# First raw-engine version of the layernorm, linear-attention and Hadamard feed-forward kernel: split-fp16 matmuls, weight preparation and a software-pipelined loop over eight chunks

A Trainium2 kernel in raw Bass, reviewed for correctness before it was run.

## The reference

~~~python
import numpy as np
import jax
import jax.numpy as jnp
def _softmax(x, axis=-1):
    return jax.nn.softmax(x, axis=axis)
def _gelu(x):
    return jax.nn.gelu(x, approximate=True)
def _silu(x):
    return jax.nn.silu(x)
def _sigmoid(x):
    return jax.nn.sigmoid(x)
def _layernorm(x, axis=-1, eps=1e-05):
    m = jnp.mean(x, axis=axis, keepdims=True)
    v = jnp.var(x, axis=axis, keepdims=True)
    return (x - m) / jnp.sqrt(v + eps)
def _scatter_add(tgt, idx, src, axis=0):
    return tgt.at[idx].add(src)
def _segment_sum(src, seg, n):
    return jax.ops.segment_sum(src, seg, n)
kernel_name = 'mk_recurrent_d1_jaxref_r4_6749d9'
def setup_inputs(seed: int=0):
    np.random.seed(seed)
    _w = jnp.asarray
    def _L0_attn_setup():
        import jax, jax.numpy as jnp
        import numpy as np
        D_MODEL = 512
        N_HEADS = 16
        HEAD_DIM = D_MODEL // N_HEADS
        SCALE = HEAD_DIM ** (-0.5)
        key = jax.random.key(seed)
        ks = jax.random.split(key, 9)
        B, L, D = (4, 1024, D_MODEL)
        s = 1.0 / np.sqrt(D)
        inp = {'x': jax.random.normal(ks[0], (B, L, D), dtype=jnp.float32)}
        inp['Wq'] = jax.random.normal(ks[1], (D, D), dtype=jnp.float32) * s
        inp['bq'] = jnp.zeros((D,), dtype=jnp.float32)
        inp['Wk'] = jax.random.normal(ks[2], (D, D), dtype=jnp.float32) * s
        inp['bk'] = jnp.zeros((D,), dtype=jnp.float32)
        inp['Wv'] = jax.random.normal(ks[3], (D, D), dtype=jnp.float32) * s
        inp['bv'] = jnp.zeros((D,), dtype=jnp.float32)
        inp['Wo'] = jax.random.normal(ks[4], (D, D), dtype=jnp.float32) * s
        inp['bo'] = jnp.zeros((D,), dtype=jnp.float32)
        return inp
    _L0_attn_in = _L0_attn_setup()
    def _L0_ffn_setup():
        import jax, jax.numpy as jnp
        import numpy as np
        HIDDEN = 512
        INTER = 2048
        SCALE = 64.0
        def fwht(x):
            orig_shape = x.shape
            n = orig_shape[-1]
            x = x.reshape(-1, n)
            h = 1
            while h < n:
                x = x.reshape(-1, n // (2 * h), 2, h)
                a, b = (x[:, :, 0, :], x[:, :, 1, :])
                x = jnp.stack([a + b, a - b], axis=2).reshape(-1, n)
                h *= 2
            return (x / jnp.sqrt(jnp.asarray(n, x.dtype))).reshape(orig_shape)
        key = jax.random.key(seed)
        ks = jax.random.split(key, 8)
        inp = jax.random.normal(ks[0], (4, 512, HIDDEN), dtype=jnp.float32)
        SU_ug = jnp.where(jax.random.bernoulli(ks[1], 0.5, (HIDDEN,)), 1.0, -1.0).astype(jnp.float32)
        SU_dp = jnp.where(jax.random.bernoulli(ks[2], 0.5, (INTER,)), 1.0, -1.0).astype(jnp.float32)
        Wscale_ug = jax.random.uniform(ks[3], (2 * INTER,), jnp.float32, 0.5, 1.5)
        Wscale_dp = jax.random.uniform(ks[4], (HIDDEN,), jnp.float32, 0.5, 1.5)
        W_up = jax.random.normal(ks[5], (INTER, HIDDEN), dtype=jnp.float32) * 0.02
        W_gate = jax.random.normal(ks[6], (INTER, HIDDEN), dtype=jnp.float32) * 0.02
        W_down = jax.random.normal(ks[7], (HIDDEN, INTER), dtype=jnp.float32) * 0.02
        return {'input': inp, 'SU_ug': SU_ug, 'SU_dp': SU_dp, 'Wscale_ug': Wscale_ug, 'Wscale_dp': Wscale_dp, 'W_up': W_up, 'W_gate': W_gate, 'W_down': W_down}
    _L0_ffn_in = _L0_ffn_setup()
    _d = {'L0_attn_x': _L0_attn_in['x'], 'L0_attn_Wq': _L0_attn_in['Wq'], 'L0_attn_bq': _L0_attn_in['bq'], 'L0_attn_Wk': _L0_attn_in['Wk'], 'L0_attn_bk': _L0_attn_in['bk'], 'L0_attn_Wv': _L0_attn_in['Wv'], 'L0_attn_bv': _L0_attn_in['bv'], 'L0_attn_Wo': _L0_attn_in['Wo'], 'L0_attn_bo': _L0_attn_in['bo'], 'L0_ffn_SU_ug': _L0_ffn_in['SU_ug'], 'L0_ffn_SU_dp': _L0_ffn_in['SU_dp'], 'L0_ffn_Wscale_ug': _L0_ffn_in['Wscale_ug'], 'L0_ffn_Wscale_dp': _L0_ffn_in['Wscale_dp'], 'L0_ffn_W_up': _L0_ffn_in['W_up'], 'L0_ffn_W_gate': _L0_ffn_in['W_gate'], 'L0_ffn_W_down': _L0_ffn_in['W_down']}
    _x0 = _d['L0_attn_x']
    _d['L0_attn_x'] = jax.random.normal(jax.random.fold_in(jax.random.key(seed), 1), (8, 512, 512), dtype=_x0.dtype)
    del _x0
    return _d
def reference(L0_attn_x, L0_attn_Wq, L0_attn_bq, L0_attn_Wk, L0_attn_bk, L0_attn_Wv, L0_attn_bv, L0_attn_Wo, L0_attn_bo, L0_ffn_SU_ug, L0_ffn_SU_dp, L0_ffn_Wscale_ug, L0_ffn_Wscale_dp, L0_ffn_W_up, L0_ffn_W_gate, L0_ffn_W_down):
    def _L0_attn_ref(x, Wq, bq, Wk, bk, Wv, bv, Wo, bo):
        import jax, jax.numpy as jnp
        import numpy as np
        D_MODEL = 512
        N_HEADS = 16
        HEAD_DIM = D_MODEL // N_HEADS
        SCALE = HEAD_DIM ** (-0.5)
        B, L, D = x.shape
        H, Hd = (N_HEADS, HEAD_DIM)
        q = jnp.einsum('bld,ed->ble', x, Wq) + bq
        k = jnp.einsum('bld,ed->ble', x, Wk) + bk
        v = jnp.einsum('bld,ed->ble', x, Wv) + bv
        phi_q = jax.nn.elu(q) + 1.0
        phi_k = jax.nn.elu(k) + 1.0
        phi_q = phi_q.reshape(B, L, H, Hd)
        phi_k = phi_k.reshape(B, L, H, Hd)
        v = v.reshape(B, L, H, Hd)
        kv_sum = jnp.cumsum(phi_k * v, axis=1)
        context = (phi_q * kv_sum).reshape(B, L, D) * SCALE
        return jnp.einsum('bld,ed->ble', context, Wo) + bo
    def _L0_ffn_ref(input, SU_ug, SU_dp, Wscale_ug, Wscale_dp, W_up, W_gate, W_down):
        import jax, jax.numpy as jnp
        import numpy as np
        HIDDEN = 512
        INTER = 2048
        SCALE = 64.0
        def fwht(x):
            orig_shape = x.shape
            n = orig_shape[-1]
            x = x.reshape(-1, n)
            h = 1
            while h < n:
                x = x.reshape(-1, n // (2 * h), 2, h)
                a, b = (x[:, :, 0, :], x[:, :, 1, :])
                x = jnp.stack([a + b, a - b], axis=2).reshape(-1, n)
                h *= 2
            return (x / jnp.sqrt(jnp.asarray(n, x.dtype))).reshape(orig_shape)
        n = SU_ug.shape[0]
        x = input.reshape(-1, n)
        x = fwht(x * SU_ug) / SCALE
        x_up = x @ W_up.T * (Wscale_ug[:INTER] * SCALE)
        x_gate = x @ W_gate.T * (Wscale_ug[INTER:] * SCALE)
        x = jax.nn.silu(x_gate) * x_up
        x = fwht(x * SU_dp) / SCALE
        x = x @ W_down.T * (Wscale_dp * SCALE)
        return x.reshape(input.shape)
    x = L0_attn_x
    xn = _layernorm(x, axis=-1)
    s = _L0_attn_ref(xn, L0_attn_Wq, L0_attn_bq, L0_attn_Wk, L0_attn_bk, L0_attn_Wv, L0_attn_bv, L0_attn_Wo, L0_attn_bo)
    g = _silu(_L0_ffn_ref(xn, L0_ffn_SU_ug, L0_ffn_SU_dp, L0_ffn_Wscale_ug, L0_ffn_Wscale_dp, L0_ffn_W_up, L0_ffn_W_gate, L0_ffn_W_down))
    x = x + s * g
    return x
_drawn_inputs = setup_inputs
def setup_inputs(seed=0):
    import zlib
    import numpy as np
    out = dict(_drawn_inputs(seed))
    spreads = {'L0_attn_bq': (0.0, 0.305),
     'L0_attn_bk': (0.0, 0.281),
     'L0_attn_bv': (0.0, 0.1),
     'L0_attn_bo': (0.0, 0.8)}
    factors = {}
    for name, (base, spread) in spreads.items():
        noise = np.random.default_rng([zlib.crc32(name.encode()), seed]).standard_normal(out[name].shape)
        drawn = base * np.exp(spread * noise) if base else spread * noise
        out[name] = jnp.asarray(drawn.astype(out[name].dtype))
    for name, factor in factors.items():
        out[name] = (out[name] * factor).astype(out[name].dtype)
    return out
~~~

## The kernel

A first version; none has passed the check yet.

The kernel folds both Hadamard transforms and the sign vectors into the feed-forward weights once. It then splits every weight and activation into a high and a low fp16 half, scaled by powers of two, so that three fp16 products stand in for one fp32 product. Each of the eight batches of 512 tokens is one chunk. Hand-placed counting semaphores order the five engines, and the next chunk's layernorm and transposes run under the current chunk's feed-forward.

~~~python
from contextlib import ExitStack
import concourse.bass as bass
from concourse import mybir
F32 = mybir.dt.float32
F16 = mybir.dt.float16
I32 = mybir.dt.int32
ALU = mybir.AluOpType
ACT = mybir.ActivationFunctionType
AX_X = mybir.AxisListType.X
REDUCE_MAX = bass.bass_isa.ReduceOp.max
P = 128
CHUNKS, T, D = 8, 512, 512
F = 2048
HEAD_DIM = D // 16
KB = D // P
TB = T // P
NI = F // P
BLOCKS = F // 512
EPS = 1e-5
X_SCALE = 1024.0
TOP = 14
TINY = 27
EXPONENT = 0x7F800000
BK, BV, BQ, SU_UG, SU_DP, WS_GATE, WS_UP = 0, 4, 8, 12, 16, 32, 48
VECS = 64
K, V, Q, O = range(4)
M_SU_UG, M_SU_DP, M_WS_DP, M_UG, M_DOWN, M_COEF = 4, 5, 6, 7, 7 + 2 * BLOCKS, 8 + 2 * BLOCKS
MAXIMA = M_COEF + 1
GATE, UP = 0, 1
HI, LO = 0, 1
def build(nc, x, wk_t, wv_t, wq_t, wo_t, gate_t, up_t, down_t, vecs, rows, ident_in, hada_in, out):
    with ExitStack() as ctx:
        def sb(name, shape, dt=F32):
            return ctx.enter_context(nc.sbuf_tensor(name, shape, dt))
        def sem(name):
            return ctx.enter_context(nc.semaphore(name))
        w_attn = sb("w_attn", [P, 4, 2, KB, D], F16)
        w_ug = sb("w_ug", [P, 2 * BLOCKS * KB * 512])
        w_down = sb("w_down", [P, NI * D])
        ug_raw = w_ug[:, :].rearrange("p (m b k n) -> p m b k n", m=2, b=BLOCKS, k=KB)
        ug = w_ug[:, :].bitcast(F16).rearrange("p (m b k s n) -> p m b k s n", m=2, b=BLOCKS, k=KB, s=2)
        down_raw = w_down[:, :].rearrange("p (k n) -> p k n", k=NI)
        down = w_down[:, :].bitcast(F16).rearrange("p (k s n) -> p k s n", k=NI, s=2)
        x_ln = sb("x_ln", [P, TB, D])
        x_res = sb("x_res", [P, TB, D])
        xt = sb("xt", [P, 2, KB, T], F16)
        e_k, r_k = sb("e_k", [P, T]), sb("r_k", [P, T])
        e_q, r_q = sb("e_q", [P, T]), sb("r_q", [P, T])
        v_sb = sb("v_sb", [P, T])
        ctx_f = sb("ctx_f", [P, KB, T])
        ctx_s = sb("ctx_s", [P, 2, KB, T], F16)
        scratch = sb("scratch", [P, 4096])
        silu = scratch[:, 0:1024].rearrange("p (r n) -> p r n", r=2)
        gate_g = scratch[:, 1024:2048].rearrange("p (r n) -> p r n", r=2)
        h_s = scratch[:, 2048:3072].bitcast(F16).rearrange("p (r s n) -> p r s n", r=2, s=2)
        h_f = scratch[:, 3072:3584]
        s_f = scratch[:, 3584:4096]
        fly = scratch[:, 0:2048]
        raw_o = scratch[:, 2048:4096].rearrange("p (k n) -> p k n", k=KB)
        raw_attn = [ctx_f[:, :, :],
                    ctx_s[:, :, :, :].rearrange("p s k n -> p (s k n)").bitcast(F32)
                    .rearrange("p (k n) -> p k n", k=KB),
                    x_res[:, :, :], raw_o]
        vec = sb("vec", [P, VECS])
        row = sb("row", [P, 2, D])
        bo_row, ws_dp_row = row[:, 0, :], row[:, 1, :]
        ident = sb("ident", [P, P])
        hada = sb("hada", [P, P])
        amax = sb("amax", [P, MAXIMA])
        amax_all = sb("amax_all", [P, MAXIMA])
        pw = sb("pw", [P, NI])
        s_attn, i_attn = sb("s_attn", [P, 4]), sb("i_attn", [P, 4])
        s_ug, i_ug = sb("s_ug", [P, 2 * BLOCKS]), sb("i_ug", [P, 2 * BLOCKS])
        coef_ug = sb("coef_ug", [P, 2 * BLOCKS, KB])
        bound = sb("bound", [P, NI])
        s_h, i_h = sb("s_h", [P, NI]), sb("i_h", [P, NI])
        gate_out = sb("gate_out", [P, NI])
        up_out = sb("up_out", [P, NI])
        coef_down = sb("coef_down", [P, NI])
        s_d, i_d = sb("s_d", [P, 1]), sb("i_d", [P, 1])
        su2 = sb("su2", [P, 1])
        stats = sb("stats", [P, TB, 6])
        mean_var = sb("mean_var", [P, TB, 2])
        var_eps, rstd = sb("var_eps", [P, TB]), sb("rstd", [P, TB])
        minus_half = sb("minus_half", [P, TB])
        ctx_max, ctx_max_all = sb("ctx_max", [P, KB + 1]), sb("ctx_max_all", [P, 1])
        s_c, i_c, o_out = sb("s_c", [P, 1]), sb("i_c", [P, 1]), sb("o_out", [P, 1])
        ring = [ctx.enter_context(nc.psum_tensor(f"ring{i}", [P, 512], F32)) for i in range(4)]
        down_ps = [ctx.enter_context(nc.psum_tensor(f"down{i}", [P, 512], F32)) for i in range(TB)]
        consts_loaded = sem("consts_loaded")
        attn_raw_loaded = [sem(f"attn_raw_loaded{m}") for m in range(4)]
        ug_raw_loaded = [sem(f"ug_raw_loaded{b}") for b in range(BLOCKS)]
        down_raw_loaded = sem("down_raw_loaded")
        x_ln_loaded, x_res_loaded, out_stored = sem("x_ln_loaded"), sem("x_res_loaded"), sem("out_stored")
        prep_step = sem("prep_step")
        dve_step = sem("dve_step")
        half_set = sem("half_set")
        max_ready, max_all_ready = sem("max_ready"), sem("max_all_ready")
        attn_hi, attn_split = sem("attn_hi"), sem("attn_split")
        flown = sem("flown")
        hada_done, ffn_hi, ffn_split = sem("hada_done"), sem("ffn_hi"), sem("ffn_split")
        coef_ready = sem("coef_ready")
        var_ready, rstd_ready = sem("var_ready"), sem("rstd_ready")
        xn_ready, xp_done, xt_hi, xt_ready = sem("xn_ready"), sem("xp_done"), sem("xt_hi"), sem("xt_ready")
        qkv_done = sem("qkv_done")
        k_evicted, v_evicted, q_evicted = sem("k_evicted"), sem("v_evicted"), sem("q_evicted")
        v_used, ctx_made = sem("v_used"), sem("ctx_made")
        ctx_max_ready, ctx_max_all_ready, ctx_split = sem("ctx_max_ready"), sem("ctx_max_all_ready"), sem("ctx_split")
        gate_done, up_done = sem("gate_done"), sem("up_done")
        silu_ready, up_read, h_ready, down_step = sem("silu_ready"), sem("up_read"), sem("h_ready"), sem("down_step")
        gate_ready = sem("gate_ready")
        o_done, o_read, out_ready = sem("o_done"), sem("o_read"), sem("out_ready")
        block = ctx.enter_context(nc.Block())
        def tokens(i):
            return x[i, :, :].rearrange("(t p) d -> p t d", p=P)
        @block.sync
        def _(sp):
            def load_x_ln(c):
                sp.dma_start(x_ln[:, :, :], tokens(c)).then_inc(x_ln_loaded, 16)
            def load_x_res(c):
                sp.dma_start(x_res[:, :, :], tokens(c)).then_inc(x_res_loaded, 16)
            def store(c):
                for t in range(TB):
                    sp.wait_ge(out_ready, 4 * c + t + 1)
                    sp.dma_start(out[c, t * P:(t + 1) * P, :], x_res[:, t, :]).then_inc(out_stored, 16)
                sp.wait_ge(out_stored, 64 * c + 64)
            load_x_ln(0)
            sp.dma_start(vec[:, :], vecs).then_inc(consts_loaded, 16)
            sp.dma_start(ident[:, :], ident_in).then_inc(consts_loaded, 16)
            for m, w in ((K, wk_t), (V, wv_t), (Q, wq_t)):
                sp.dma_start(raw_attn[m], w.rearrange("(k p) n -> p k n", p=P)).then_inc(attn_raw_loaded[m], 16)
            sp.dma_start(hada[:, :], hada_in).then_inc(consts_loaded, 16)
            sp.dma_start(row[:, :, :], rows.partition_broadcast(P)).then_inc(consts_loaded, 16)
            sp.dma_start(raw_attn[O], wo_t.rearrange("(k p) n -> p k n", p=P)).then_inc(attn_raw_loaded[O], 16)
            for b in range(BLOCKS):
                for m, w in ((GATE, gate_t), (UP, up_t)):
                    sp.dma_start(ug_raw[:, m, b, :, :],
                                 w[:, b * 512:(b + 1) * 512].rearrange("(k p) n -> p k n", p=P)) \
                        .then_inc(ug_raw_loaded[b], 16)
            sp.dma_start(down_raw, down_t.rearrange("(k p) n -> p k n", p=P)).then_inc(down_raw_loaded, 16)
            sp.wait_ge(attn_split, 12)
            load_x_res(0)
            sp.wait_ge(xp_done, 4)
            load_x_ln(1)
            with sp.Fori(0, CHUNKS - 2) as c:
                sp.wait_ge(xp_done, 4 * c + 8)
                load_x_ln(c + 2)
                store(c)
                load_x_res(c + 1)
            store(CHUNKS - 2)
            load_x_res(CHUNKS - 1)
            store(CHUNKS - 1)
        @block.gpsimd
        def _(pool):
            pool.memset(minus_half[:, :], -0.5).then_inc(half_set, 1)
            pool.wait_ge(half_set, 1)
            def rstd_of(n):
                pool.wait_ge(var_ready, n + 1)
                pool.tensor_tensor(rstd[:, :], var_eps[:, :], minus_half[:, :], ALU.pow).then_inc(rstd_ready, 1)
            def ctx_max_of(c):
                pool.wait_ge(ctx_max_ready, c + 1)
                pool.partition_all_reduce(ctx_max_all[:, :], ctx_max[:, KB:KB + 1], P, REDUCE_MAX) \
                    .then_inc(ctx_max_all_ready, 1)
            def weight_max(n, a, b):
                pool.wait_ge(max_ready, n + 1)
                pool.partition_all_reduce(amax_all[:, a:b], amax[:, a:b], P, REDUCE_MAX) \
                    .then_inc(max_all_ready, 1)
            rstd_of(0)
            weight_max(0, K, O)
            weight_max(1, O, M_UG)
            ctx_max_of(0)
            for b in range(BLOCKS):
                weight_max(2 + b, M_UG + 2 * b, M_UG + 2 * b + 2)
            weight_max(2 + BLOCKS, M_DOWN, MAXIMA)
            rstd_of(1)
            with pool.Fori(1, CHUNKS - 1) as c:
                ctx_max_of(c)
                rstd_of(c + 1)
            ctx_max_of(CHUNKS - 1)
        @block.scalar
        def _(act):
            def split_attn(m):
                for k in range(KB):
                    act.activation(w_attn[:, m, HI, k, :], raw_attn[m][:, k, :], ACT.Copy,
                                   scale=s_attn[:, m:m + 1]).then_inc(attn_hi, 1)
            def xt_high(c):
                for k in range(KB):
                    act.wait_ge(xp_done, 4 * c + k + 1)
                    act.activation(xt[:, HI, k, :], ring[k][:, :], ACT.Copy).then_inc(xt_hi, 1)
            def evict_qkv(c):
                for f in range(KB):
                    for j, m in enumerate((K, V, Q)):
                        n = 3 * f + j
                        bank = ring[n % 4]
                        act.wait_ge(qkv_done, 12 * c + n + 1)
                        unscale = i_attn[:, m:m + 1]
                        if m == V:
                            if not (isinstance(c, int) and c == 0 and f == 0):
                                act.wait_ge(v_used, 4 * c + f)
                            act.activation(v_sb[:, :], bank[:, :], ACT.Identity,
                                           bias=vec[:, BV + f:BV + f + 1], scale=unscale).then_inc(v_evicted, 1)
                            continue
                        e, r, b, done = (e_k, r_k, BK, k_evicted) if m == K else (e_q, r_q, BQ, q_evicted)
                        if not (isinstance(c, int) and c == 0 and f == 0):
                            act.wait_ge(ctx_made, 4 * c + f)
                        act.activation(e[:, :], bank[:, :], ACT.Exp, bias=vec[:, b + f:b + f + 1], scale=unscale)
                        act.activation(r[:, :], bank[:, :], ACT.Relu, bias=vec[:, b + f:b + f + 1],
                                       scale=unscale).then_inc(done, 1)
            def silu_gates(c):
                for i in range(NI):
                    act.wait_ge(gate_done, 16 * c + i + 1)
                    if not (isinstance(c, int) and c == 0 and i < 2):
                        act.wait_ge(up_read, 16 * c + i - 1)
                    act.activation(silu[:, i % 2, :], ring[(12 + 2 * i) % 4][:, :], ACT.Silu,
                                   scale=gate_out[:, i:i + 1]).then_inc(silu_ready, 1)
            def silu_outs(c):
                act.wait_ge(down_step, 16 * c + 16)
                for t in range(TB):
                    if not (isinstance(c, int) and c == 0 and t < 2):
                        act.wait_ge(out_ready, 4 * c + t - 1)
                    act.activation(gate_g[:, t % 2, :], down_ps[t][:, :], ACT.Silu,
                                   scale=i_d[:, 0:1]).then_inc(gate_ready, 1)
            for n, m in enumerate((K, V, Q)):
                act.wait_ge(coef_ready, 1)
                split_attn(m)
            xt_high(0)
            evict_qkv(0)
            act.wait_ge(coef_ready, 2)
            split_attn(O)
            n = 0
            for b in range(BLOCKS):
                act.wait_ge(coef_ready, 3 + b)
                for m in (GATE, UP):
                    for k in range(KB):
                        act.wait_ge(hada_done, n + 1)
                        act.activation(ug[:, m, b, k, HI, :], down_ps[n % 4][:, :], ACT.Copy,
                                       scale=coef_ug[:, 2 * b + m, k:k + 1]).then_inc(ffn_hi, 1)
                        n += 1
            act.wait_ge(coef_ready, 3 + BLOCKS)
            silu_gates(0)
            xt_high(1)
            silu_outs(0)
            with act.Fori(1, CHUNKS - 1) as c:
                evict_qkv(c)
                silu_gates(c)
                xt_high(c + 1)
                silu_outs(c)
            evict_qkv(CHUNKS - 1)
            silu_gates(CHUNKS - 1)
            silu_outs(CHUNKS - 1)
        @block.vector
        def _(dve):
            class Chain:
                def __init__(self, counter, base):
                    self.counter, self.base, self.n = counter, base, 0
                def after(self, ins):
                    self.n += 1
                    ins.then_inc(self.counter, 1)
                    dve.wait_ge(self.counter, self.base + self.n)
            prep = Chain(prep_step, 0)
            def pow2(chain, src, factor, scale, inverse):
                t = pw[:, 0:src.free_size()]
                chain.after(dve.tensor_scalar(t, src, factor, None, ALU.mult))
                chain.after(dve.tensor_scalar(t.bitcast(I32), t.bitcast(I32), EXPONENT, None, ALU.bitwise_and))
                chain.after(dve.tensor_scalar(inverse.bitcast(I32), t.bitcast(I32), float(TINY << 23),
                                              -float(TOP << 23), ALU.max, ALU.add))
                chain.after(dve.tensor_scalar(scale.bitcast(I32), inverse.bitcast(I32), -1.0,
                                              float(254 << 23), ALU.mult, ALU.add))
            def absmax(dst, src):
                return dve.tensor_reduce(dst, src, AX_X, ALU.max, apply_absolute_value=True)
            def flat(ap):
                return ap.rearrange("p k n -> p (k n)")
            def ln_stats(c, chain):
                dve.wait_ge(x_ln_loaded, 16 * c + 16)
                for t in range(TB):
                    last = dve.bn_stats(stats[:, t, :], x_ln[:, t, :])
                chain.after(last)
                for t in range(TB):
                    last = dve.bn_aggr(mean_var[:, t, :], stats[:, t, :])
                chain.after(last)
                dve.tensor_scalar(var_eps[:, :], mean_var[:, :, 1], EPS, None, ALU.add).then_inc(var_ready, 1)
            def ln_scale(c, chain):
                dve.wait_ge(rstd_ready, c + 1)
                chain.after(dve.tensor_scalar(rstd[:, :], rstd[:, :], X_SCALE, None, ALU.mult))
            def normalise(t):
                dve.tensor_scalar(x_ln[:, t, :], x_ln[:, t, :], mean_var[:, t, 0:1], rstd[:, t:t + 1],
                                  ALU.subtract, ALU.mult).then_inc(xn_ready, 1)
            def xt_low(c):
                for k in range(KB):
                    dve.wait_ge(xt_hi, 4 * c + k + 1)
                    dve.tensor_tensor(xt[:, LO, k, :], ring[k][:, :], xt[:, HI, k, :], ALU.subtract) \
                        .then_inc(xt_ready, 1)
            def attention(c, chain):
                for f in range(KB):
                    dve.wait_ge(k_evicted, 4 * c + f + 1)
                    chain.after(dve.scalar_tensor_tensor(e_k[:, :], e_k[:, :], 1.0, r_k[:, :], ALU.min, ALU.add))
                    dve.wait_ge(v_evicted, 4 * c + f + 1)
                    dve.tensor_tensor(e_k[:, :], e_k[:, :], v_sb[:, :], ALU.mult).then_inc(v_used, 1)
                    dve.wait_ge(v_used, 4 * c + f + 1)
                    dve.tensor_tensor_scan(r_k[:, :], e_k[:, :], e_k[:, :], 0.0, ALU.add, ALU.bypass)
                    dve.wait_ge(q_evicted, 4 * c + f + 1)
                    chain.after(dve.scalar_tensor_tensor(e_q[:, :], e_q[:, :], 1.0, r_q[:, :], ALU.min, ALU.add))
                    dve.tensor_tensor(ctx_f[:, f, :], e_q[:, :], r_k[:, :], ALU.mult).then_inc(ctx_made, 1)
                    dve.wait_ge(ctx_made, 4 * c + f + 1)
                    last = absmax(ctx_max[:, f:f + 1], ctx_f[:, f, :])
                chain.after(last)
                dve.tensor_reduce(ctx_max[:, KB:KB + 1], ctx_max[:, 0:KB], AX_X, ALU.max).then_inc(ctx_max_ready, 1)
            def ctx_scale(c, chain):
                dve.wait_ge(ctx_max_all_ready, c + 1)
                pow2(chain, ctx_max_all[:, 0:1], 1.0, s_c[:, :], i_c[:, :])
                chain.after(dve.tensor_scalar(o_out[:, :], i_c[:, :], i_attn[:, O:O + 1], HEAD_DIM ** -0.5,
                                              ALU.mult, ALU.mult))
            def split_ctx(f, chain):
                chain.after(dve.tensor_scalar(ctx_s[:, HI, f, :], ctx_f[:, f, :], s_c[:, 0:1], None, ALU.mult))
                dve.scalar_tensor_tensor(ctx_s[:, LO, f, :], ctx_f[:, f, :], s_c[:, 0:1], ctx_s[:, HI, f, :],
                                         ALU.mult, ALU.subtract).then_inc(ctx_split, 1)
            def hidden(c, i, chain):
                dve.wait_ge(silu_ready, 16 * c + i + 1)
                dve.wait_ge(up_done, 16 * c + i + 1)
                dve.scalar_tensor_tensor(h_f, ring[(13 + 2 * i) % 4][:, :], up_out[:, i:i + 1], silu[:, i % 2, :],
                                         ALU.mult, ALU.mult).then_inc(up_read, 1)
                dve.wait_ge(up_read, 16 * c + i + 1)
                if not (isinstance(c, int) and c == 0 and i < 2):
                    dve.wait_ge(down_step, 16 * c + i - 1)
                chain.after(dve.tensor_copy(h_s[:, i % 2, HI, :], h_f))
                dve.tensor_tensor(h_s[:, i % 2, LO, :], h_f, h_s[:, i % 2, HI, :], ALU.subtract).then_inc(h_ready, 1)
            def outputs(c, chain):
                for t in range(TB):
                    dve.wait_ge(o_done, 4 * c + t + 1)
                    dve.scalar_tensor_tensor(s_f, ring[t][:, :], o_out[:, 0:1], bo_row, ALU.mult, ALU.add) \
                        .then_inc(o_read, 1)
                    dve.wait_ge(o_read, 4 * c + t + 1)
                    dve.wait_ge(gate_ready, 4 * c + t + 1)
                    chain.after(dve.tensor_tensor(s_f, s_f, gate_g[:, t % 2, :], ALU.mult))
                    if t == 0:
                        dve.wait_ge(x_res_loaded, 16 * c + 16)
                    dve.tensor_tensor(x_res[:, t, :], x_res[:, t, :], s_f, ALU.add).then_inc(out_ready, 1)
            def feed_forward(c, chain, last):
                for i in range(NI):
                    hidden(c, i, chain)
                    if i == 1:
                        ctx_scale(c, chain)
                    if 2 <= i < 2 + KB:
                        split_ctx(i - 2, chain)
                    if not last and i == 6:
                        ln_stats(c + 1, chain)
                    if not last and i == 8:
                        ln_scale(c + 1, chain)
                    if not last and 9 <= i < 9 + TB:
                        normalise(i - 9)
                if not last:
                    xt_low(c + 1)
                outputs(c, chain)
            ln_stats(0, prep)
            for m in (K, V, Q):
                dve.wait_ge(attn_raw_loaded[m], 16)
                last = absmax(amax[:, m:m + 1], flat(raw_attn[m]))
            last.then_inc(max_ready, 1)
            ln_scale(0, prep)
            for t in range(TB):
                normalise(t)
            dve.wait_ge(max_all_ready, 1)
            pow2(prep, amax_all[:, K:O], 1.0, s_attn[:, K:O], i_attn[:, K:O])
            dve.tensor_scalar(i_attn[:, K:O], i_attn[:, K:O], 1.0 / X_SCALE, None, ALU.mult).then_inc(coef_ready, 1)
            def split_attn(n, m):
                for k in range(KB):
                    dve.wait_ge(attn_hi, 4 * n + k + 1)
                    dve.scalar_tensor_tensor(w_attn[:, m, LO, k, :], raw_attn[m][:, k, :], s_attn[:, m:m + 1],
                                             w_attn[:, m, HI, k, :], ALU.mult, ALU.subtract).then_inc(attn_split, 1)
            for n, m in enumerate((K, V, Q)):
                split_attn(n, m)
            xt_low(0)
            dve.wait_ge(consts_loaded, 64)
            dve.wait_ge(attn_raw_loaded[O], 16)
            absmax(amax[:, O:O + 1], flat(raw_attn[O]))
            absmax(amax[:, M_SU_UG:M_SU_UG + 1], vec[:, SU_UG:SU_UG + KB])
            absmax(amax[:, M_SU_DP:M_SU_DP + 1], vec[:, SU_DP:SU_DP + NI])
            absmax(amax[:, M_WS_DP:M_WS_DP + 1], ws_dp_row).then_inc(max_ready, 1)
            chain = Chain(dve_step, 0)
            attention(0, chain)
            dve.wait_ge(max_all_ready, 2)
            pow2(prep, amax_all[:, O:O + 1], 1.0, s_attn[:, O:O + 1], i_attn[:, O:O + 1])
            prep.after(dve.tensor_tensor(su2[:, :], amax_all[:, M_SU_UG:M_SU_UG + 1],
                                         amax_all[:, M_SU_UG:M_SU_UG + 1], ALU.mult))
            prep.after(dve.tensor_tensor(bound[:, :], vec[:, WS_GATE:WS_GATE + NI], vec[:, WS_UP:WS_UP + NI], ALU.mult))
            dve.tensor_scalar(bound[:, :], bound[:, :], su2[:, 0:1], float(D * D), ALU.mult, ALU.mult) \
                .then_inc(coef_ready, 1)
            split_attn(3, O)
            def butterfly(src, dst, half):
                a = src.rearrange("p (a two b) n -> p a two b n", two=2, b=half)
                d = dst.rearrange("p (a two b) n -> p a two b n", two=2, b=half)
                dve.tensor_tensor(d[:, :, 0], a[:, :, 0], a[:, :, 1], ALU.add)
                return dve.tensor_tensor(d[:, :, 1], a[:, :, 0], a[:, :, 1], ALU.subtract)
            fly_ug = fly.rearrange("p (k n) -> p k n", k=KB)
            fly_down = fly.rearrange("p (k n) -> p k n", k=NI)
            n = 0
            for b in range(BLOCKS):
                dve.wait_ge(ug_raw_loaded[b], 32)
                for m in (GATE, UP):
                    c0 = M_UG + 2 * b + m
                    last = absmax(amax[:, c0:c0 + 1], flat(ug_raw[:, m, b, :, :]))
                last.then_inc(max_ready, 1)
                for m in (GATE, UP):
                    prep.after(butterfly(ug_raw[:, m, b, :, :], fly_ug, 1))
                    butterfly(fly_ug, ug_raw[:, m, b, :, :], 2).then_inc(flown, 1)
                dve.wait_ge(max_all_ready, 3 + b)
                prep.after(dve.tensor_scalar(pw[:, 2:4], amax_all[:, M_UG + 2 * b:M_UG + 2 * b + 2],
                                             amax_all[:, M_SU_UG:M_SU_UG + 1], None, ALU.mult))
                pow2(prep, pw[:, 2:4], float(D), s_ug[:, 2 * b:2 * b + 2], i_ug[:, 2 * b:2 * b + 2])
                for m in (GATE, UP):
                    last = dve.tensor_scalar(coef_ug[:, 2 * b + m, :], vec[:, SU_UG:SU_UG + KB],
                                             s_ug[:, 2 * b + m:2 * b + m + 1], None, ALU.mult)
                last.then_inc(coef_ready, 1)
                dve.wait_ge(coef_ready, 3 + b)
                four = slice(4 * b, 4 * b + 4)
                prep.after(dve.tensor_scalar(bound[:, four], bound[:, four],
                                             amax_all[:, M_UG + 2 * b:M_UG + 2 * b + 1],
                                             amax_all[:, M_UG + 2 * b + 1:M_UG + 2 * b + 2], ALU.mult, ALU.mult))
                unscale = D ** -0.5 / X_SCALE
                dve.tensor_scalar(gate_out[:, four], vec[:, WS_GATE + 4 * b:WS_GATE + 4 * b + 4],
                                  i_ug[:, 2 * b:2 * b + 1], unscale, ALU.mult, ALU.mult)
                prep.after(dve.tensor_scalar(up_out[:, four], vec[:, WS_UP + 4 * b:WS_UP + 4 * b + 4],
                                             i_ug[:, 2 * b + 1:2 * b + 2], unscale, ALU.mult, ALU.mult))
                for m in (GATE, UP):
                    for k in range(KB):
                        dve.wait_ge(ffn_hi, n + 1)
                        dve.scalar_tensor_tensor(ug[:, m, b, k, LO, :], down_ps[n % 4][:, :],
                                                 coef_ug[:, 2 * b + m, k:k + 1], ug[:, m, b, k, HI, :],
                                                 ALU.mult, ALU.subtract).then_inc(ffn_split, 1)
                        n += 1
            pow2(prep, bound[:, :], 1.0, s_h[:, :], i_h[:, :])
            prep.after(dve.tensor_tensor(up_out[:, :], up_out[:, :], s_h[:, :], ALU.mult))
            prep.after(dve.tensor_tensor(coef_down[:, :], vec[:, SU_DP:SU_DP + NI], i_h[:, :], ALU.mult))
            absmax(amax[:, M_COEF:M_COEF + 1], coef_down[:, :])
            dve.wait_ge(down_raw_loaded, 16)
            absmax(amax[:, M_DOWN:M_DOWN + 1], w_down[:, :]).then_inc(max_ready, 1)
            for g in range(4):
                cols = down_raw[:, :, g * P:(g + 1) * P]
                for src, dst, half in ((cols, fly_down, 1), (fly_down, cols, 2), (cols, fly_down, 4)):
                    prep.after(butterfly(src, dst, half))
                last = butterfly(fly_down, cols, 8)
                if g < 3:
                    prep.after(last)
            last.then_inc(flown, 1)
            dve.wait_ge(max_all_ready, 3 + BLOCKS)
            prep.after(dve.tensor_tensor(pw[:, 4:5], amax_all[:, M_COEF:M_COEF + 1],
                                         amax_all[:, M_WS_DP:M_WS_DP + 1], ALU.mult))
            prep.after(dve.tensor_tensor(pw[:, 4:5], pw[:, 4:5], amax_all[:, M_DOWN:M_DOWN + 1], ALU.mult))
            pow2(prep, pw[:, 4:5], float(F), s_d[:, :], i_d[:, :])
            prep.after(dve.tensor_scalar(coef_down[:, :], coef_down[:, :], s_d[:, 0:1], None, ALU.mult))
            dve.tensor_scalar(i_d[:, :], i_d[:, :], F ** -0.5, None, ALU.mult).then_inc(coef_ready, 1)
            for k in range(NI):
                dve.wait_ge(hada_done, n + 1)
                prep.after(dve.scalar_tensor_tensor(h_f, down_ps[n % 4][:, :], coef_down[:, k:k + 1], ws_dp_row,
                                                    ALU.mult, ALU.mult))
                prep.after(dve.tensor_copy(down[:, k, HI, :], h_f))
                dve.tensor_tensor(down[:, k, LO, :], h_f, down[:, k, HI, :], ALU.subtract).then_inc(ffn_split, 1)
                n += 1
            feed_forward(0, chain, False)
            steps = chain.n
            with dve.Fori(1, CHUNKS - 1) as c:
                chain = Chain(dve_step, c * steps)
                attention(c, chain)
                feed_forward(c, chain, False)
                assert chain.n == steps
            chain = Chain(dve_step, (CHUNKS - 1) * steps)
            attention(CHUNKS - 1, chain)
            feed_forward(CHUNKS - 1, chain, True)
        @block.tensor
        def _(pe):
            def product(bank, pairs):
                for n, (lhs, rhs) in enumerate(pairs):
                    mm = pe.matmul(bank[:, :], lhs, rhs, start=(n == 0), stop=(n == len(pairs) - 1))
                return mm
            def transposes(c):
                pe.wait_ge(xn_ready, 4 * c + 4)
                for k in range(KB):
                    if not (isinstance(c, int) and c == 0):
                        if k % 2 == 0:
                            pe.wait_ge(silu_ready, 16 * c - 1 + k // 2)
                        else:
                            pe.wait_ge(up_read, 16 * c - 1 + k // 2)
                    for t in range(TB):
                        mm = pe.transpose(ring[k][:, t * P:(t + 1) * P], x_ln[:, t, k * P:(k + 1) * P], ident[:, :])
                    mm.then_inc(xp_done, 1)
            def qkv(c):
                pe.wait_ge(xt_ready, 4 * c + 4)
                for f in range(KB):
                    for j, m in enumerate((K, V, Q)):
                        n = 3 * f + j
                        if n < 4:
                            if not (isinstance(c, int) and c == 0):
                                pe.wait_ge(o_read, 4 * c - 4 + n + 1)
                        else:
                            before = (n - 4) // 3
                            pe.wait_ge((k_evicted, v_evicted, q_evicted)[(n - 4) % 3], 4 * c + before + 1)
                        if isinstance(c, int) and c == 0 and f == 0:
                            pe.wait_ge(attn_split, 4 * j + 4)
                        cols = slice(f * P, (f + 1) * P)
                        pairs = []
                        for k in range(KB):
                            w_hi, w_lo = w_attn[:, m, HI, k, cols], w_attn[:, m, LO, k, cols]
                            pairs += [(w_hi, xt[:, HI, k, :]), (w_hi, xt[:, LO, k, :]), (w_lo, xt[:, HI, k, :])]
                        product(ring[n % 4], pairs).then_inc(qkv_done, 1)
            def gate_or_up(c, i, m):
                n = 2 * i + m
                if n < 4:
                    pe.wait_ge((k_evicted, v_evicted, q_evicted)[(8 + n) % 3], 4 * c + (8 + n) // 3 + 1)
                else:
                    pe.wait_ge(silu_ready if m == GATE else up_read, 16 * c + i - 1)
                if isinstance(c, int) and c == 0 and i % 4 == 0:
                    pe.wait_ge(ffn_split, 8 * (i // 4) + 4 * m + 4)
                cols = slice(i % 4 * P, (i % 4 + 1) * P)
                pairs = []
                for k in range(KB):
                    w_hi, w_lo = ug[:, m, i // 4, k, HI, cols], ug[:, m, i // 4, k, LO, cols]
                    pairs += [(w_hi, xt[:, HI, k, :]), (w_hi, xt[:, LO, k, :]), (w_lo, xt[:, HI, k, :])]
                product(ring[(12 + n) % 4], pairs).then_inc(gate_done if m == GATE else up_done, 1)
            def down_product(c, i):
                if i == 0:
                    if isinstance(c, int) and c == 0:
                        pe.wait_ge(ffn_split, 2 * BLOCKS * KB + NI)
                    else:
                        pe.wait_ge(gate_ready, 4 * c)
                pe.wait_ge(h_ready, 16 * c + i + 1)
                for t in range(TB):
                    cols = slice(t * P, (t + 1) * P)
                    pairs = ((h_s[:, i % 2, HI, cols], down[:, i, HI, :]), (h_s[:, i % 2, HI, cols], down[:, i, LO, :]),
                             (h_s[:, i % 2, LO, cols], down[:, i, HI, :]))
                    for n, (lhs, rhs) in enumerate(pairs):
                        mm = pe.matmul(down_ps[t][:, :], lhs, rhs, start=(i == 0 and n == 0),
                                       stop=(i == NI - 1 and n == 2))
                mm.then_inc(down_step, 1)
            def out_product(c, last):
                pe.wait_ge(ctx_split, 4 * c + 4)
                if isinstance(c, int) and c == 0:
                    pe.wait_ge(attn_split, 16)
                for t in range(TB):
                    if not last:
                        pe.wait_ge(xt_ready, 4 * c + 4 + t + 1)
                    elif t % 2 == 0:
                        pe.wait_ge(silu_ready, 16 * c + 15 + t // 2)
                    else:
                        pe.wait_ge(up_read, 16 * c + 15 + t // 2)
                    cols = slice(t * P, (t + 1) * P)
                    pairs = []
                    for f in range(KB):
                        c_hi, c_lo = ctx_s[:, HI, f, cols], ctx_s[:, LO, f, cols]
                        pairs += [(c_hi, w_attn[:, O, HI, f, :]), (c_hi, w_attn[:, O, LO, f, :]),
                                  (c_lo, w_attn[:, O, HI, f, :])]
                    product(ring[t], pairs).then_inc(o_done, 1)
            def feed_forward(c, last):
                for i in range(NI):
                    gate_or_up(c, i, GATE)
                    gate_or_up(c, i, UP)
                    if i >= 1:
                        down_product(c, i - 1)
                if not last:
                    transposes(c + 1)
                down_product(c, NI - 1)
                out_product(c, last)
            pe.wait_ge(consts_loaded, 64)
            transposes(0)
            qkv(0)
            n = 0
            for b in range(BLOCKS):
                for m in (GATE, UP):
                    pe.wait_ge(flown, 2 * b + m + 1)
                    for k in range(KB):
                        if n >= 4:
                            pe.wait_ge(ffn_split, n - 3)
                        pe.matmul(down_ps[n % 4][:, :], hada[:, :], ug_raw[:, m, b, k, :], start=True, stop=True) \
                            .then_inc(hada_done, 1)
                        n += 1
            pe.wait_ge(flown, 2 * BLOCKS + 1)
            for k in range(NI):
                pe.wait_ge(ffn_split, n - 3)
                pe.matmul(down_ps[n % 4][:, :], hada[:, :], down_raw[:, k, :], start=True, stop=True) \
                    .then_inc(hada_done, 1)
                n += 1
            feed_forward(0, False)
            with pe.Fori(1, CHUNKS - 1) as c:
                qkv(c)
                feed_forward(c, False)
            qkv(CHUNKS - 1)
            feed_forward(CHUNKS - 1, True)
def kernel(**inputs):
    import numpy as np
    import concourse.bacc as bacc
    from concourse.bass_utils import run_bass_kernel_spmd
    def part(name):
        return np.asarray(inputs[name])
    def by_partition(v):
        return np.asarray(v).reshape(-1, P).T
    hadamard = np.ones((1, 1), np.float32)
    while hadamard.shape[0] < P:
        hadamard = np.block([[hadamard, hadamard], [hadamard, -hadamard]])
    ws_ug = part("L0_ffn_Wscale_ug")
    arrays = {
        "x": part("L0_attn_x"),
        "wk_t": part("L0_attn_Wk").T, "wv_t": part("L0_attn_Wv").T, "wq_t": part("L0_attn_Wq").T,
        "wo_t": part("L0_attn_Wo").T,
        "gate_t": part("L0_ffn_W_gate").T, "up_t": part("L0_ffn_W_up").T, "down_t": part("L0_ffn_W_down").T,
        "vecs": np.concatenate([by_partition(v) for v in (
            part("L0_attn_bk"), part("L0_attn_bv"), part("L0_attn_bq"), part("L0_ffn_SU_ug"),
            part("L0_ffn_SU_dp"), ws_ug[F:], ws_ug[:F])], axis=1),
        "rows": np.stack([part("L0_attn_bo"), part("L0_ffn_Wscale_dp")]),
        "ident": np.eye(P, dtype=np.float32),
        "hadamard": hadamard,
    }
    arrays = {f"in_{k}": np.ascontiguousarray(v) for k, v in arrays.items()}
    nc = bacc.Bacc("TRN2", target_bir_lowering=False, num_devices=1)
    args = [nc.dram_tensor(k, v.shape, mybir.dt.from_np(v.dtype), kind="ExternalInput").ap()
            for k, v in arrays.items()]
    args.append(nc.dram_tensor("out", (CHUNKS, T, D), F32, kind="ExternalOutput").ap())
    build(nc, *args)
    r = run_bass_kernel_spmd(nc, [arrays], core_ids=[0])
    return r.results[0]["out"]
~~~

## The check

The check is the build for the chip, then a run in the instruction-level simulator with its race detector on. The run must end, and the outputs must be finite and agree with the reference within bounds. The ways it can end:

A. it passes
B. a data race: two accesses to the same memory (SBUF, PSUM or DRAM) that nothing orders, a PSUM bank conflict among them
C. a semaphore race: a wait that different increments can meet, or an increment or clear that is not ordered with a wait and can change what the wait sees
D. deadlock or hang: instructions wait on each other for ever, whether the build finds the cycle, the simulator stops, or the run times out
E. NaN or inf turns up in an output or on the way
F. wrong values: finite, but they differ from the reference by more than the check allows
G. a read of memory that was never written or still holds another tile's data, or an access out of bounds
H. the build refuses the kernel: no space, an operand or instruction that the hardware rules do not allow, or a check of the builder such as low-precision accumulation
I. the chip stops the program with an error

## The review, before the run

**Space.** The large SBUF tensors sum to 204,032 bytes per partition and the small ones to about 1.5 KB. The Trainium skill's SBUF page gives roughly 208 KiB usable (212,992 bytes), so they fit. Four `ring` and four `down_ps` tensors take all eight PSUM banks.

**Ring banks.**
- Products 0..11 of `qkv` and 0..31 of gate/up all land on `n % 4`.
- Gate/up `n < 4` waits for qkv product `8 + n`. For n = 0 that is Q of f = 2, waiting for `q_evicted` at 4c+3, which is right.
- Later products wait for 16c+i-1, the reader of i-2.
- `transposes(c+1)` waits for 16c+15 or 16c+16 on `silu_ready` and `up_read`, matching gate and up 14 and 15.
- `out_product` waits for `xt_ready` 4c+5+t. The next `qkv` waits for `o_read` 4c-3+n.
- ACT and DVE never read one bank together: `xt_low` waits for `xt_hi`, and silu and up use different banks.

**down_ps.** Preparation reuses a bank only after `ffn_split` reaches n-3. The total is 32+16 = 48, which `down_product(0, 0)` awaits. Later chunks wait for `gate_ready` 4c.

**Aliased memory.**
- K raw is `ctx_f`, V raw is `ctx_s` and Q raw is `x_res`. DVE overwrites the first two only after `attn_hi`, and `load_x_res(0)` waits for `attn_split` 12.
- `raw_o` lies under `h_s`, `h_f` and `s_f`, which are first written after `split_attn(3, O)`.
- `fly` lies under `silu` and `gate_g`. ACT waits for `coef_ready` 7 first, and the increments are 1+1+4+1 = 7.
- The fp16 halves of `w_ug` and `w_down` overwrite only the block that `hada_done` says PE has read.

**Counters.**
- `max_ready` and `max_all_ready` reach 7 each, and Pool's order matches DVE's.
- `flown` reaches 9.
- The DVE chain takes 9+5+4+16+3+4 = 41 steps per chunk, and the loop asserts this.
- `consts_loaded`, `ug_raw_loaded` and `out_stored` are shared by several DMAs, but every wait asks for the full sum (64, 32, 64c+64).
- Each remaining counter has one incrementing engine, or one DMA in flight at a time.

**Cycles.**
- PE transposes chunk c+1 before `down_product(c, 15)`. It needs `xn_ready`, produced at i = 9..12, and `up_read` 16c+16, which comes before `hidden(15)` waits for `down_step` 16c+14. That step was issued in PE's i = 14 trip, so the order closes.
- SP issues `load_x_ln(c+2)` before `store(c)`, and its `xp_done` condition does not need the store.

**Same-engine hazards.** Read-after-write on DVE goes through `Chain.after` or a self-wait. Some producers carry no increment, such as the scan into `r_k` and the first three `bn_stats`. They rely on a later DVE instruction's completion, which the in-order queue gives. Reuse of `h_f`, `s_f` and `fly` without a wait is write-after-read in order. Write-after-write cases are all separated by a wait.

**Operands.** No DVE instruction has two PSUM inputs, and all operands start at partition 0. Butterflies need at most three free dimensions, which the 3-D patterns of `tensor_tensor` allow (the skill's DVE scalar-operands page). Pool never touches PSUM.

**Numerics.**
- `pow2` works on multiples of 2^23, exact in fp32, and maps the bound into [2^14, 2^15), below the fp16 limit.
- |xn|·1024 is at most about 23,170.
- The hidden bound `D * D` follows from Cauchy-Schwarz on both factors.
- H_512 is H_4 over k times H_128 over p, and H_2048 uses halves 1, 2, 4 and 8. The factors 64 and 1/64 cancel.
- elu+1 is min(exp, 1)+relu. Each chunk is one batch, so restarting the cumulative sum is correct.

**Least trust.** `tensor_tensor_scan(..., ALU.add, ALU.bypass)` needs bypass to return the running sum rather than the second operand. Next come `ALU.pow` on Pool, the integer immediate in `bitwise_and`, and the many loop-dependent waits inside `Fori`. These are builder and ALU semantics that the code cannot settle. Nothing traced contradicts them.

Chances: A 66%, B 8%, C 3%, D 4%, E 2%, F 6%, G 2%, H 8%, I 1%.

Forecast: A

## The result

The version failed with a data race.

~~~text
RaceCondition: Single-core race (core 0)
WRITE(scratch) without proper synchronization with prior op READ(scratch) which is DVE instruction #84, but this WRITE is only synchronized with DVE instructions through #82.
Prior Instruction I-857 : DVE TensorTensor out=[dt.float32@w_ug_set+1024:[[16384, 128], [1, 1024]]] in=[dt.float32@scratch_set:[[4096, 128], [1, 1024]], dt.float32@scratch_set+1024:[[4096, 128], [1, 1024]]] op=AluOpType.subtract  update:S[flown]++1
Current Instruction I-858 : DVE TensorTensor out=[dt.float32@scratch_set:[[4096, 128], [1024, 2], [1, 512]]] in=[dt.float32@w_ug_set+8192:[[16384, 128], [1024, 2], [1, 512]], dt.float32@w_ug_set+8704:[[16384, 128], [1024, 2], [1, 512]]] op=AluOpType.add 
~~~

## The repair

A later version passed the same check. Against the failing version:

~~~diff
--- before.py
+++ after.py
@@ -95,6 +95,7 @@
         prep_step = sem("prep_step")
         dve_step = sem("dve_step")
         half_set = sem("half_set")
+        pool_passed, dve_passed = sem("pool_passed"), sem("dve_passed")
         max_ready, max_all_ready = sem("max_ready"), sem("max_all_ready")
         attn_hi, attn_split = sem("attn_hi"), sem("attn_split")
         flown = sem("flown")
@@ -159,6 +160,7 @@
                 pool.tensor_tensor(rstd[:, :], var_eps[:, :], minus_half[:, :], ALU.pow).then_inc(rstd_ready, 1)
             def ctx_max_of(c):
                 pool.wait_ge(ctx_max_ready, c + 1)
+                pool.sem_inc(pool_passed, 1)
                 pool.partition_all_reduce(ctx_max_all[:, :], ctx_max[:, KB:KB + 1], P, REDUCE_MAX) \
                     .then_inc(ctx_max_all_ready, 1)
             def weight_max(n, a, b):
@@ -275,6 +277,7 @@
                 for t in range(TB):
                     last = dve.bn_stats(stats[:, t, :], x_ln[:, t, :])
                 chain.after(last)
+                dve.sem_inc(dve_passed, 1)
                 for t in range(TB):
                     last = dve.bn_aggr(mean_var[:, t, :], stats[:, t, :])
                 chain.after(last)
@@ -317,6 +320,8 @@
             def hidden(c, i, chain):
                 dve.wait_ge(silu_ready, 16 * c + i + 1)
                 dve.wait_ge(up_done, 16 * c + i + 1)
+                if not (isinstance(c, int) and c == 0 and i == 0):
+                    dve.wait_ge(h_ready, 16 * c + i)
                 dve.scalar_tensor_tensor(h_f, ring[(13 + 2 * i) % 4][:, :], up_out[:, i:i + 1], silu[:, i % 2, :],
                                          ALU.mult, ALU.mult).then_inc(up_read, 1)
                 dve.wait_ge(up_read, 16 * c + i + 1)
@@ -327,6 +332,8 @@
             def outputs(c, chain):
                 for t in range(TB):
                     dve.wait_ge(o_done, 4 * c + t + 1)
+                    if not (isinstance(c, int) and c == 0 and t == 0):
+                        dve.wait_ge(out_ready, 4 * c + t)
                     dve.scalar_tensor_tensor(s_f, ring[t][:, :], o_out[:, 0:1], bo_row, ALU.mult, ALU.add) \
                         .then_inc(o_read, 1)
                     dve.wait_ge(o_read, 4 * c + t + 1)
@@ -401,6 +408,8 @@
                     last = absmax(amax[:, c0:c0 + 1], flat(ug_raw[:, m, b, :, :]))
                 last.then_inc(max_ready, 1)
                 for m in (GATE, UP):
+                    if b or m:
+                        dve.wait_ge(flown, 2 * b + m)
                     prep.after(butterfly(ug_raw[:, m, b, :, :], fly_ug, 1))
                     butterfly(fly_ug, ug_raw[:, m, b, :, :], 2).then_inc(flown, 1)
                 dve.wait_ge(max_all_ready, 3 + b)
@@ -434,6 +443,7 @@
             absmax(amax[:, M_COEF:M_COEF + 1], coef_down[:, :])
             dve.wait_ge(down_raw_loaded, 16)
             absmax(amax[:, M_DOWN:M_DOWN + 1], w_down[:, :]).then_inc(max_ready, 1)
+            dve.wait_ge(flown, 2 * BLOCKS)
             for g in range(4):
                 cols = down_raw[:, :, g * P:(g + 1) * P]
                 for src, dst, half in ((cols, fly_down, 1), (fly_down, cols, 2), (cols, fly_down, 4)):
@@ -451,11 +461,13 @@
             dve.tensor_scalar(i_d[:, :], i_d[:, :], F ** -0.5, None, ALU.mult).then_inc(coef_ready, 1)
             for k in range(NI):
                 dve.wait_ge(hada_done, n + 1)
+                dve.wait_ge(ffn_split, n)
                 prep.after(dve.scalar_tensor_tensor(h_f, down_ps[n % 4][:, :], coef_down[:, k:k + 1], ws_dp_row,
                                                     ALU.mult, ALU.mult))
                 prep.after(dve.tensor_copy(down[:, k, HI, :], h_f))
                 dve.tensor_tensor(down[:, k, LO, :], h_f, down[:, k, HI, :], ALU.subtract).then_inc(ffn_split, 1)
                 n += 1
+            dve.wait_ge(ffn_split, n)
             feed_forward(0, chain, False)
             steps = chain.n
             with dve.Fori(1, CHUNKS - 1) as c:
~~~

## Which parts matter

Each of these was run through the same check:

- the repair without its part at lines 162 to 278 (from `pool.partition_all_reduce(ctx_max_all[:, :], ctx_max[:, KB:KB + 1], P,`) of the failing version: passed the check
- the repair without its part at lines 437 to 437 (from `for g in range(4):`) of the failing version: passed the check
- only the part of the repair at lines 98 to 98 (from `max_ready, max_all_ready = sem("max_ready"), sem("max_all_ready")`) of the failing version: failed with a data race, as before
- only the part of the repair at lines 320 to 320 (from `dve.scalar_tensor_tensor(h_f, ring[(13 + 2 * i) % 4][:, :], up_out[:, `) of the failing version: failed with a data race, as before
- only the part of the repair at lines 330 to 404 (from `dve.scalar_tensor_tensor(s_f, ring[t][:, :], o_out[:, 0:1], bo_row, AL`) of the failing version: failed with a data race, as before
- only the part of the repair at lines 437 to 437 (from `for g in range(4):`) of the failing version: failed with a data race, as before

## Why

**The fault.** `fly` is a single buffer, `scratch[:, 0:2048]`, and both trips of this loop use it:

`prep.after(butterfly(ug_raw[:, m, b, :, :], fly_ug, 1))`
`butterfly(fly_ug, ug_raw[:, m, b, :, :], 2).then_inc(flown, 1)`

The first line waits for its own last instruction through `prep_step`. The second only increments `flown`, and DVE does not wait on it. The next trip's first butterfly then writes `fly` while nothing but program order stands between it and the previous trip's reads.

**The message.** `w_ug` is laid out (m, b, k, n), so one step of m is 4·4·512 = 8192 elements.

- The prior instruction writes `w_ug` at +1024. That is m = GATE, b = 0, k = 2 and 3: the subtract of the second butterfly. It reads `scratch` at 0..1023 and 1024..2047 and carries the `flown` increment.
- The current instruction reads `w_ug` at +8192 and +8704. That is m = UP, b = 0: the add of the first butterfly. It writes `scratch` at 0..511 and 1024..1535, inside what the prior one reads.
- The GATE trip's first butterfly ends in an instruction that `prep.after` waits for. The second butterfly's add and subtract follow it. This fits the printed #82 as the last synchronized instruction and #84 as the unsynchronized reader.

The detector therefore does not take DVE program order as ordering for a write after a read. It wants a semaphore wait that covers the reader or a later DVE instruction.

**What removes it.** For the reported pair it is `dve.wait_ge(flown, 2 * b + m)`. At b = 0, m = UP it asks for 1, which is the increment the prior instruction posts when it completes. This is a real order between the two accesses, not a way around the check. For m = GATE at b ≥ 1 the wait looks redundant, since the preceding block has `prep.after` waits on DVE instructions later than its last read of `fly`. That split was not run.

**It was not the only such place.** The part at lines 330 to 404 holds this wait and the `out_ready` wait in `outputs`. Alone, it still failed with a data race. That run's message is not printed. By reading, these places have the same form:

- In the down-weight preparation, the subtract reads `h_f` and increments `ffn_split`, and the next k writes `h_f`. Waiting for `hada_done` n+1 implies only `ffn_split` n-3, through PE's wait. The repair adds `dve.wait_ge(ffn_split, n)` in the loop and again before `feed_forward(0, chain, False)`.
- In `hidden`, the low-half subtract reads `h_f`, and the next `hidden` writes it. The repair waits for `h_ready`. That part alone also failed.
- In `outputs`, the add into `x_res` reads `s_f`, and the next t writes it. The repair waits for `out_ready`.

No run removes or isolates these waits further, so it is not settled which of them the check strictly needs.

**What has nothing to do with it.**

- `pool.sem_inc(pool_passed, 1)` and `dve.sem_inc(dve_passed, 1)`: the repair passes without that part, and no line of the diff waits on either semaphore. Their declaration alone failed as before.
- `dve.wait_ge(flown, 2 * BLOCKS)` before the `g` loop: the repair passes without it, and alone it failed. DVE has by then waited on `prep_step` for instructions issued after the last `flown` increment.

## On a chip

The evidence does not settle this. The Trainium skill's VectorE page reports stale data for a read after a write on the same engine without a semaphore, but this pair is a write after a read, for which no page reports a measurement of harm or safety. What is certain is only that the checker objects.

## The review in hindsight

The review reached the exact buffers and waved them through: "Reuse of `h_f`, `s_f` and `fly` without a wait is write-after-read in order." It assumed that DVE program order counts as ordering for a write after a read, while the same paragraph required a wait for read-after-write. The check includes a race detector, so each such pair needed a semaphore path.

Listing the waits after `butterfly(fly_ug, ug_raw[:, m, b, :, :], 2).then_inc(flown, 1)` would have shown none before the next trip writes `fly_ug`. For `h_f`, the arithmetic of `hada_done` against `ffn_split` leaves a gap of three.

"Least trust" went to the scan, `ALU.pow`, the integer immediate and the loop-dependent waits inside `Fori`. The repair leaves the first three as they were and passes; it adds `h_ready` and `out_ready` waits that also run inside `Fori`. The counts for `flown`, `max_ready` and the chain were not touched by the repair either.

## What to carry to other kernels

When one scratch buffer is reused by successive loop trips on a single engine, look for a wait between the last reader of one trip and the first writer of the next. An increment on the reader orders nothing on that engine until that engine waits for it, directly or through another engine's wait. The race detector used here rejected a DVE write after a DVE read that rested on program order alone. After finding one such place, search for every buffer reused in the same way: ordering only the reported pair and one other buffer still left a race here.
